# A change to a kernel

A Trainium2 kernel in raw Bass. Each change is traced through the code before it is run; then its result is given, and at the end why.

## The inputs

The reference program's inputs, by name, type and shape:

~~~text
L0_attn_X: float32 [4, 1024, 256]
L0_attn_Wq: float32 [256, 256]
L0_attn_Wk: float32 [256, 256]
L0_attn_Wv: float32 [256, 256]
L0_attn_Wo: float32 [256, 256]
L0_ffn_SU_ug: float32 [256]
L0_ffn_SU_dp: float32 [1024]
L0_ffn_Wscale_ug: float32 [2048]
L0_ffn_Wscale_dp: float32 [256]
L0_ffn_W_up: float32 [1024, 256]
L0_ffn_W_gate: float32 [1024, 256]
L0_ffn_W_down: float32 [256, 1024]
~~~

## The kernel

This version passes the check below. Parts that the changes do not touch are left out, as marked.

~~~python
import concourse.bass as bass
from concourse import mybir
from contextlib import ExitStack
F32 = mybir.dt.float32
F32R = mybir.dt.float32r
BF16 = mybir.dt.bfloat16
ALU = mybir.AluOpType
ACT = mybir.ActivationFunctionType
AX = mybir.AxisListType
P = 128
B, T, D, H, DH = (4, 1024, 256, 16, 16)
INTER = 1024
SCALE = DH ** (-0.5)
EPS = 1e-05
CH = 512
NTOK = B * T
NCHUNK = NTOK // CH
QC = T // CH
TPC = CH // P
DC = D // P
IB = INTER // P
TB = T // P
HG = 4
NG = H // HG
NU = B * NG
NPAIR = HG // 2
SLOT = 64
ROWS = 3 * DH
IMAGES = 2 * DH
VW = 2 * DH
HALF = DH // 2
# ... lines 32 to 34 left out
LAST = NCHUNK - 1
TILES = []
for i in range(TB):
# ... lines 38 to 67 left out
ORDER = (3, 4, 5, 0, 6, 1, 7, 2)
FFN_ORDER = (4, 0, 1, 2, 3, 5, 6, 7)
# ... lines 70 to 73 left out
for n in range(NEARLY + 1):
    todo = gates_and_ups(n) + downs(n)
    for k, numbers in ((2 * n + 1, (0, 0, 4, 4)), (2 * n + 2, (4, 4, 0, 0)), (2 * n + 3, (4, 4))):
        if k >= NCHUNK:
# ... lines 78 to 91 left out
for k in range(NCHUNK):
    for place, turn in enumerate((('Q', k), ('K', k), ('X', k + 1), ('V', k))):
        sequence += [turn] if turn != ('X', NCHUNK) else []
# ... lines 95 to 117 left out
LATE_HALVES = ((PV_BANK, slice(0, CH // 2)), (5, slice(CH // 2, CH)))
END = round_of(NU - 1, 0)
FIN = ((LAST - 1, slice(0, CH)), (LAST, slice(0, CH // 2)), (LAST, slice(CH // 2, CH)))
CHAIN = [{'load': -3, 'recip': -2, 'keep': -1, 'spread': 0, 'scale': 1, 'high': 2, 'low': 2, 'more': 3, 'piece': 5,
          'sum': 5, 'out': 6},
         {'load': 5, 'recip': 6, 'keep': 7, 'spread': 8, 'scale': 9, 'high': 10, 'low': 10, 'more': 11, 'piece': 12,
# ... lines 124 to 129 left out
for what, later in (('load', -2), ('recip', -1), ('keep', -1), ('spread', 0), ('scale', 1), ('high', 2), ('low', 2)):
    chain_at[END + later, what] = LAST - 1
for what, later in (('load', 1), ('recip', 1), ('keep', 2), ('spread', 2), ('scale', 2), ('high', 3), ('low', 3)):
    chain_at[END + later, what] = LAST
groups_of = lambda ch: NG - 1 if ch >= LAST - 1 else NG
rows_of = lambda ch, o: HG * DH * min(NG // DC, groups_of(ch) - NG // DC * o)
# ... lines 136 to 158 left out
for n in range(NEARLY, NCHUNK):
    todo += [j for j in left_over if j[0] != 'down'] if n == NEARLY else gates_and_ups(n)
    turns = [('turn', n + 1, d) for d in range(DC)] if n + 1 < NCHUNK else []
# ... lines 162 to 230 left out
        for late, to in ((late_act, acts), (late_dve, dves)):
# ... lines 232 to 314 left out
    give(('divide', LAST, m), PAIR_B[m - 1:m])
for o in range(DC):
    bank_of['piece', LAST, o, 1] = PAIR_A[o]
    give(('piece', LAST, o, 1), (PAIR_A[o],))
    bank_of['piece', LAST, o, 2] = LATE_HALVES[o][0]
HID_AT = 16512
WUG_AT = 69248
NA, NUP = (3, 2)
QK_LOADS = 8
class Shared:
    def __init__(self, nc, ctx):
        sb = lambda name, shape, dt=F32: ctx.enter_context(nc.sbuf_tensor(name, shape, dt))
        sem = lambda name: ctx.enter_context(nc.semaphore(name))
        self.raw = sb('raw', [P, 2 * IB * CH])
        self.hid_hi = nc.alloc_sbuf_tensor_at('hid_hi', [P, IB, CH], F32R, offset=HID_AT)
# ... lines 330 to 335 stand in the diff
        self.k_s = [sb('k_s0', [P, QC, NPAIR, CH], F32R)]
        self.wug_hi = sb('wug_hi', [P, DC, 2 * INTER], F32R)
        self.wug_lo = sb('wug_lo', [P, DC, 2 * INTER], F32R)
        self.late = nc.alloc_sbuf_tensor_at('late', [P, 5 * DC, CH], F32, offset=WUG_AT)
        self.wd_hi = sb('wd_hi', [P, IB, D], F32R)
        self.wd_lo = sb('wd_lo', [P, IB, D], F32R)
        self.xh = sb('xh1', [P, DC, CH], F32R)
        self.xl = sb('xl1', [P, DC, CH], F32R)
        self.a_sb = sb('a_sb', [P, NA, CH])
        self.u_sb = sb('u_sb', [P, NUP, CH])
        self.y_sb = sb('y_sb', [P, DC, CH])
        self.half_gate = sb('half_gate', [P, IB])
        self.half_both = sb('half_both', [P, IB])
        self.half_down = sb('half_down', [P, DC])
        self.rstd = sb('rstd', [P, NCHUNK, TPC])
        self.shift_x = sb('shift_x', [P, NCHUNK, TPC])
        self.qk_out = [sem(f'qk_out{i}') for i in range(2)]
        self.v_out = [sem(f'v_out{i}') for i in range(2)]
        self.qk_in = [[sem(f'qk_in{i}{h}') for h in range(QC)] for i in range(2)]
        self.gate_ok, self.up_ok, self.t_ok, self.a_ok, self.u_ok = (
            sem('gate_ok'), sem('up_ok'), sem('t_ok'), sem('a_ok'), sem('u_ok'))
        self.hid_ok, self.hh_ok, self.hl_ok, self.down_ok = (sem('hid_ok'), sem('hh_ok'), sem('hl_ok'), sem('down_ok'))
        self.ty_ok, self.y_ok = (sem('ty_ok'), sem('y_ok'))
        self.y_out = [sem(f'y_out{o}') for o in range(DC)]
def load_qk(eng, scr, q, k, v, half, done):
    b, g = divmod(v, NG)
    for which, dst, lead, tail in ((0, q, DH, 0), (1, k, 0, IMAGES)):
        for e in range(2):
            for row, n in ((SLOT * e + lead, IMAGES), (SLOT * e + tail, DH)):
                src = scr['qk'][which, b, half, 0:n, g, e, :, :]
                eng.dma_start(dst[row:row + n, half, :, :].bitcast(F32), src).then_inc(done, 16)
def ffn_features(pe, ps, sh, bank, ib, first_col, done):
    cols = slice(first_col + ib * P, first_col + (ib + 1) * P)
    terms = [(w, a, d) for d in range(DC)
             for w, a in ((sh.wug_hi, sh.xh), (sh.wug_hi, sh.xl), (sh.wug_lo, sh.xh))]
    for m, (w, a, d) in enumerate(terms):
        last = pe.matmul(ps[:, bank, :], w[:, d, cols], a[:, d, :], start=m == 0, stop=m == len(terms) - 1)
    last.then_inc(done, 1)
def ffn_down(pe, ps, sh, bank, n, o, q):
    per = IB // QUARTERS
    pe.wait_ge(sh.hl_ok, nth_hid(n, per * (q + 1)))
    cols = slice(o * P, (o + 1) * P)
# ... lines 378 to 382 left out
def gate_tanh(act, ps, sh, bank, n, ib):
# ... lines 384 to 387 left out
    act.activation(sh.a_sb[:, m % NA, :], ps[:, bank, :], ACT.Tanh, scale=sh.half_gate[:, ib:ib + 1]).then_inc(sh.t_ok, 1)
def take_up(act, ps, sh, bank, n, ib):
# ... lines 390 to 393 left out
    act.mul(sh.u_sb[:, m % NUP, :], ps[:, bank, :], sh.half_both[:, ib:ib + 1]).then_inc(sh.u_ok, 1)
def outer_tanh(act, ps, sh, bank, n, o):
# ... lines 396 to 398 left out
    act.activation(sh.y_sb[:, o, :], ps[:, bank, :], ACT.Tanh, scale=sh.half_down[:, o:o + 1]).then_inc(sh.ty_ok, 1)
# ... lines 400 to 426 left out
def first_block(nc, ps, io, scr, sh):
# ... lines 428 to 430 left out
    with ctx:
        sb = lambda name, shape, dt=F32: ctx.enter_context(nc.sbuf_tensor(name, shape, dt))
        sem = lambda name: ctx.enter_context(nc.semaphore(name))
# ... lines 434 to 444 left out
        wqkv = sb('wqkv_raw', [P, DC, 3 * D])
        wqkv_hi = sb('wqkv_hi', [P, DC, 3 * D], F32R)
        wqkv_lo = sb('wqkv_lo', [P, DC, 3 * D], F32R)
        wd = sh.raw[:, 0:2 * IB * D].rearrange('p (s i n) -> p s i n', s=2, i=IB)
        wug = sh.raw[:, 2 * IB * D:].rearrange('p (s d n) -> p s d n', s=NUG, d=DC)
        x_sb = sb('x_sb', [P, 2, TPC, D])
# ... lines 451 to 459 left out
        v_st = sb('v_st', [P, 2, NG, 2, HG * DH])
# ... lines 461 to 466 left out
        ones_ok, ident_ok, ones_set = (sem('ones_ok'), sem('ident_ok'), sem('ones_set'))
# ... lines 468 to 479 left out
        halves = (slice(0, TPC // 2), slice(TPC // 2, TPC))
# ... lines 481 to 487 left out
        def _(eng):
            def load_table(half):
                cols = slice(half * CH, (half + 1) * CH)
                eng.dma_start(table[:, :, cols], io['table'][:, :, cols]).then_inc(table_in[half], 16)
            def store_kinds(k, which):
                b, half = divmod(ORDER[k], QC)
                for n in range(4):
                    if n == 0:
                        eng.wait_ge(kind_hi_ok[which], k + 1)
                    if n == 2:
                        eng.wait_ge(kind_lo_ok[which], k + 1)
                    dst = scr['qk'][which, b, half, n * HALF:(n + 1) * HALF, :, :, :, :]
                    eng.dma_start(dst.rearrange('r g e x t -> (r g e x) t'),
                                  kinds[which][:, n, :].bitcast(F32)).then_inc(sh.qk_out[which], 16)
# ... lines 502 to 520 left out
            for k in range(NCHUNK):
                if k:
                    store_kinds(k - 1, 1)
                if k + 2 < NCHUNK:
# ... lines 525 to 527 left out
                if k == 6:
                    eng.wait_ge(ones_set, 1)
                    for which in range(2):
                        eng.wait_ge(sh.qk_out[which], 16 * 4 * 6)
                    for half in range(QC):
                        load_qk(eng, scr, sh.q_s[0], sh.k_s[0], 0, half, sh.qk_in[0][half])
# ... lines 534 to 542 left out
        def _(pool):
# ... lines 544 to 549 left out
            def rotate(c, which):
                pool.wait_ge(turned, 2 * c + which + 1)
                r = rot[which]
                pool.tensor_tensor(r[:, 0, 0, :], r[:, 0, 0, :], r[:, 0, 1, :], op=ALU.subtract)
                pool.tensor_tensor(r[:, 1, 0, :], r[:, 1, 0, :], r[:, 1, 1, :], op=ALU.add).then_inc(rot_ok[which], 1)
            def queries_low(c):
                pool.wait_ge(kind_hi_ok[0], c + 1)
                pool.wait_ge(rot_ok[0], c + 1)
                pool.tensor_tensor(kinds[0][:, 2:4, :], rot[0][:, :, 0, :], kinds[0][:, 0:2, :].bitcast(F32),
                                   op=ALU.subtract).then_inc(kind_lo_ok[0], 1)
            def fold_down(stage):
                step = 1 << stage
                pool.wait_ge(d_in, 16)
                if stage:
                    pool.wait_ge(d_fold, stage)
                src, dst = (wd[:, i].rearrange('p (a two b) n -> p a two b n', two=2, b=step)
                            for i in (stage % 2, 1 - stage % 2))
                for o, op in ((0, ALU.add), (1, ALU.subtract)):
# ... lines 568 to 573 stand in the diff
            pool.memset(sh.tri[:, :], 0.0).then_inc(ones_ok, 1)
            pool.wait_ge(ones_ok, 1)
            pool.affine_select(out=sh.ident[:, :], in_=sh.ident[:, :], compare_op=ALU.not_equal, fill=1.0, base=0,
                               pattern=[[-1, P]], channel_multiplier=1).then_inc(ident_ok, 1)
            pool.affine_select(out=sh.tri[:, CH - P:CH], in_=sh.tri[:, CH - P:CH], compare_op=ALU.is_ge, fill=NEG,
                               base=0, pattern=[[-1, P]], channel_multiplier=1)
            rsqrt(0)
            pool.affine_select(out=sh.mask[:, :], in_=sh.mask[:, :], compare_op=ALU.is_ge, fill=NEG, base=SLOT,
                               pattern=[[-1, 2 * P]], channel_multiplier=1)
            pool.affine_select(out=sh.one_hot[:, :], in_=sh.one_hot[:, :], compare_op=ALU.not_equal, fill=1.0, base=SLOT,
                               pattern=[[-1, 2 * P]], channel_multiplier=1)
            pool.wait_ge(wq_hi, 2)
            pool.tensor_tensor(wqkv_lo[:, :, 2 * D:], wqkv[:, :, 2 * D:], wqkv_hi[:, :, 2 * D:].bitcast(F32),
                               op=ALU.subtract).then_inc(wv_ok, 1)
            rsqrt(1)
# ... lines 589 to 591 left out
            for k in range(NCHUNK):
                for place in range(PLACES):
                    if place == 0:
                        rotate(k, 0)
                    if place == 2 and k + 2 < NCHUNK:
# ... lines 597 to 608 left out
                if k == 2:
                    pool.memset(sh.q_s[0][:, :, :, :].bitcast(F32), 0.0)
                    pool.memset(sh.k_s[0][:, :, :, :].bitcast(F32), 1.0).then_inc(ones_set, 1)
        @block.tensor
        def _(pe):
# ... lines 614 to 632 left out
            def transposes(c):
# ... lines 634 to 636 left out
                for d in range(DC):
                    for t in range(TPC):
                        last = pe.transpose(ps[:, bank + d, t * P:(t + 1) * P], x_sb[:, c % 2, t, d * P:(d + 1) * P],
                                            sh.ident[:, :])
                last.then_inc(xt_ok, 1)
            def features(c, which):
                turn = ('QK'[which], c)
# ... lines 644 to 646 left out
                for o in range(DC):
                    cols = slice((2 * which + o) * P, (2 * which + o + 1) * P)
# ... lines 649 to 654 left out
            def values(c):
# ... lines 656 to 658 left out
                for n in range(2):
                    for t in range(2):
                        tok = slice((2 * n + t) * P, (2 * n + t + 1) * P)
                        terms = [(a, w, d) for d in range(DC)
                                 for a, w in ((xh[par], wqkv_hi), (xh[par], wqkv_lo), (xl[par], wqkv_hi))]
                        for m, (a, w, d) in enumerate(terms):
                            last = pe.matmul(ps[:, bank + n, t * D:(t + 1) * D], a[:, d, tok], w[:, d, 2 * D:],
# ... lines 666 to 708 left out
            for k in range(NCHUNK):
# ... lines 710 to 720 left out
                if k + 1 < NCHUNK:
# ... lines 722 to 731 left out
        def _(act):
            def normalise(c):
                act.wait_ge(x_in[c % 2], 32 * (c // 2 + 1))
                act.wait_ge(centred, c + 1)
                for t in range(TPC):
                    last = act.activation(x_sb[:, c % 2, t, :], x_sb[:, c % 2, t, :], ACT.Identity,
                                          bias=sh.shift_x[:, ORDER[c], t:t + 1],
                                          scale=sh.rstd[:, ORDER[c], t:t + 1])
                last.then_inc(xn_ok, 1)
            def take_xh(c):
# ... lines 742 to 748 left out
                act.copy(xh[c % 2][:, :, :], ps[:, bank:bank + 2, :]).then_inc(xh_ok, 1)
            def kinds_high(c, which):
                act.wait_ge(rot_ok[which], c + 1)
                if c:
                    act.wait_ge(sh.qk_out[which], 16 * 4 * c)
                act.copy(kinds[which][:, 0:2, :], rot[which][:, :, 0, :]).then_inc(kind_hi_ok[which], 1)
            def take_v(c, n):
# ... lines 756 to 758 left out
                act.copy(v_st[:, n], ps[:, pair_at['V', c] + n, :].rearrange(
                    'p (t g n) -> p g t n', t=2, g=NG)).then_inc(v_taken, 1)
            def weights_high(i):
# ... lines 762 to 764 left out
                if i < NUG:
                    for o in range(DC):
                        cols = slice(UG_PARTS[i] * PART, (UG_PARTS[i] + 1) * PART)
                        last = act.mul(sh.wug_hi[:, o, cols], ps[:, bank + o, :], su_ug_s[:, o:o + 1])
                else:
                    for k in range(4):
                        ib = 4 * (i - NUG) + k
                        last = act.mul(sh.wd_hi[:, ib, :], ps[:, bank + k // 2, k % 2 * D:(k % 2 + 1) * D],
# ... lines 773 to 777 left out
            act.dma_start(wqkv[:, :, 0:2 * D], src[:, :, 0:2 * D]).then_inc(qkv_in[0], 16)
            act.dma_start(wqkv[:, :, 2 * D:], src[:, :, 2 * D:]).then_inc(qkv_in[1], 16)
            act.dma_start(wd[:, 0], io['wd'].rearrange('(c p) n -> p c n', p=P)).then_inc(d_in, 16)
            act.wait_ge(zeros_ok, 1)
            act.copy(table_set[:, :], zeros[:, 0:1])
            normalise(0)
            act.wait_ge(qkv_in[0], 16)
            act.copy(wqkv_hi[:, :, 0:2 * D], wqkv[:, :, 0:2 * D]).then_inc(wq_hi, 1)
# ... lines 786 to 789 left out
            act.copy(wqkv_hi[:, :, 2 * D:], wqkv[:, :, 2 * D:]).then_inc(wq_hi, 1)
# ... lines 791 to 793 left out
            def hidden_high(n, ib):
# ... lines 795 to 797 left out
                act.copy(sh.hid_hi[:, ib, :], sh.a_sb[:, nth_hid(n, ib) % NA, :]).then_inc(sh.hh_ok, 1)
# ... lines 799 to 811 left out
            for k in range(NCHUNK):
                if k:
                    kinds_high(k - 1, 1)
                if k + 1 < NCHUNK:
# ... lines 816 to 820 left out
                if k + 1 < NCHUNK:
# ... lines 822 to 830 left out
        def _(dve):
# ... lines 832 to 852 left out
            def turn(c, which):
                bank = pair_at['QK'[which], c]
                half = ORDER[c] % QC
                pos = slice(half * CH, (half + 1) * CH)
                dve.wait_ge(table_in[half], 16)
                dve.wait_ge(qk_ok, 2 * c + which + 1)
                if c:
                    dve.wait_ge(kind_lo_ok[which], c)
                dve.tensor_tensor(rot[which][:, 0], ps[:, bank:bank + 2, :], table[:, 0:2, pos], op=ALU.mult)
                dve.tensor_tensor(rot[which][:, 1], ps[:, bank:bank + 2, :], table[:, 1:3, pos],
                                  op=ALU.mult).then_inc(turned, 1)
            def kinds_low(c, which):
                dve.wait_ge(kind_hi_ok[which], c + 1)
                dve.tensor_tensor(kinds[which][:, 2:4, :], rot[which][:, :, 0, :], kinds[which][:, 0:2, :].bitcast(F32),
                                  op=ALU.subtract).then_inc(kind_lo_ok[which], 1)
# ... lines 868 to 873 left out
            def weights_low(i):
                bank = pair_at['W', i]
                dve.wait_ge(w_hi, i + 1)
                if i < NUG:
                    for o in range(DC):
                        cols = slice(UG_PARTS[i] * PART, (UG_PARTS[i] + 1) * PART)
                        last = dve.scalar_tensor_tensor(sh.wug_lo[:, o, cols], ps[:, bank + o, :], su_ug_s[:, o:o + 1],
                                                        sh.wug_hi[:, o, cols].bitcast(F32), ALU.mult, ALU.subtract)
                else:
                    for k in range(4):
                        ib = 4 * (i - NUG) + k
                        last = dve.scalar_tensor_tensor(sh.wd_lo[:, ib, :], ps[:, bank + k // 2, k % 2 * D:(k % 2 + 1) * D],
# ... lines 886 to 888 left out
            def weights_rest():
                dve.wait_ge(wq_hi, 1)
                dve.tensor_tensor(wqkv_lo[:, :, 0:2 * D], wqkv[:, :, 0:2 * D], wqkv_hi[:, :, 0:2 * D].bitcast(F32),
# ... lines 892 to 905 left out
            dve.tensor_scalar_mul(su_ug_s[:, :], su_ug[:, :], float(D) ** (-0.5)).then_inc(scale_ok, 1)
# ... lines 907 to 918 left out
            for k in range(NCHUNK):
# ... lines 920 to 925 left out
                if k + 1 < NCHUNK:
                    take_xl(k + 1)
                if k + 2 < NCHUNK:
# ... lines 929 to 937 left out
def second_block(nc, ps, io, scr, sh):
# ... lines 939 to 942 left out
    with ctx:
        sb = lambda name, shape, dt=F32: ctx.enter_context(nc.sbuf_tensor(name, shape, dt))
        sem = lambda name: ctx.enter_context(nc.semaphore(name))
        q_s = sh.q_s + [sb('q_s1', [P, QC, NPAIR, CH], F32R)]
        k_s = sh.k_s + [sb('k_s1', [P, QC, NPAIR, CH], F32R)]
        v_raw = sb('v_raw', [P, TB, HG * DH])
        v_ones = [sb(f'v_ones{i}', [P, TB, HG, VW]) for i in range(2)]
        wo_hi = sb('wo_hi', [P, DC, D], F32R)
        wo_lo = sb('wo_lo', [P, DC, D], F32R)
        shift = sb('shift', [HG * TPC, 2, QC, P], F32R)
        mx = sb('mx', [P, 2, 3, HG, TPC])
        mx_high = sb('mx_high', [P, 2, HG, TPC])
        probs = sb('probs', [P, 2, NPAIR, 2, CH])
        o_raw = [sb(f'o_raw{c}', [P, CH]) for c in range(QC)]
        x_sb = sb('x_ffn', [P, TPC, D])
# ... lines 958 to 964 left out
        wo = res[:, :, 0:D]
        wo_end = res[:, 0, D:2 * D]
        end_hi = sb('end_hi', [P, D], F32R)
        end_lo = sb('end_lo', [P, D], F32R)
        to_rows = sb('to_rows', [P, P])
        fin_hi, fin_lo = (q_s[0][:, half, :, :] for half in range(2))
        late = lambda m: sh.late[:, DC * m:DC * (m + 1), :]
        weights_low = sh.wug_lo[:, :, :].rearrange('p d (s n) -> p (d s) n', n=CH)
        spread_of = lambda ch: late(2) if ch == LAST else spread[:, :, :]
        heads_of = lambda ch: late(3) if ch == LAST else late(4) if ch == LAST - 1 else o_in[:, :, :]
        high_of = lambda ch: weights_low[:, DC:2 * DC, :] if ch == LAST else o_hi[:, :, :]
        low_of = lambda ch: weights_low[:, 2 * DC:3 * DC, :] if ch == LAST else o_lo[:, :, :]
        rest = sh.late[:, 0:2 * DC, :].rearrange('p (s o) n -> p s o n', s=2)
        gate_of = lambda ch, o: (sh.y_sb[:, o, :] if ch == LAST else rest[:, 0, o, :] if ch == LAST - 1
                                 else spread[:, o, :])
        x_of = lambda ch, o: (rest[:, 1, o, :] if ch == LAST
                              else x_sb[:, 2 * o:2 * o + 2, :].rearrange('p t d -> p (t d)') if ch == LAST - 1
                              else o_in[:, o, :])
# ... lines 983 to 989 stand in the diff
        scored, exp_ok, cut, pv_ok, o_taken = (
            sem('scored'), sem('exp_ok'), sem('cut'), sem('pv_ok'), sem('o_taken'))
        v_in, v_set = (sem('v_in'), sem('v_set'))
        o_out = [[sem(f'o_out{c}{i}') for i in range(2)] for c in range(QC)]
        x_in, xn_ok, xt_ok, xh_ok, xl_ok = (sem('xb_in'), sem('xbn_ok'), sem('xbt_ok'), sem('xbh_ok'), sem('xbl_ok'))
        sums_in, heads_in, spread_in, more_in, inv_out = (
            [sem(f'{name}{i}') for i in range(2)] for name in ('sums_in', 'heads_in', 'spread_in', 'more_in', 'inv_out'))
        inv_ok, scaled, high, low = (sem('inv_ok'), sem('scaled'), sem('o_high'), sem('o_low'))
        early_low = sem('early_low')
        piece_ok, gated_ok, res_ok = (sem('piece_ok'), sem('gated_ok'), sem('res_ok'))
        res_out = [sem(f'res_out{o}') for o in range(DC)]
        zero_ok, end_in, rows_ok, rest_in = (sem('zero_ok'), sem('end_in'), sem('rows_ok'), sem('rest_in'))
        sums_ok, inverted, divided, fin_high, fin_low = (
            sem('sums_ok'), sem('inverted'), sem('divided'), sem('fin_high'), sem('fin_low'))
        last_ok = [sem(f'last_ok{i}') for i in range(2)]
        block = ctx.enter_context(nc.Block())
        ups = lambda z: sorted([j for j, at in pool_round.items() if at == z], key=lambda j: nth_hid(*j[1:])) if z >= 0 else [
            j for j in jobs_in(LAST, PLACES - 1) if j[0] == 'up']
        nth_x = lambda n: n - NEARLY - 1
        def heads_stored(eng, u, c):
            b, g = divmod(u, NG)
            eng.wait_ge(o_out[c][b % 2], 16 * (NG * (b // 2) + g + 1))
        end_bank = lambda m, o: bank_of['piece', LAST, o, m] if m else bank_of['piece', LAST - 1, o]
        def add_last_x(eng, m, o):
            cols = FIN[m][1]
            eng.wait_ge(gated_ok, DC * (LAST + m - 1) + o + 1)
            eng.wait_ge(rest_in, 48)
            eng.tensor_tensor(res_of(LAST, o)[:, cols], res_of(LAST, o)[:, cols], x_of(LAST, o)[:, cols],
                              op=ALU.add).then_inc(last_ok[m - 1], 1)
        @block.sync
        def _(eng):
            def load_unit(v, half):
# ... lines 1022 to 1027 stand in the diff
                b, g = divmod(v, NG)
                eng.dma_start(v_raw[:, :, :], scr['v'][b, g]).then_inc(v_in, 16)
            def load_rows(v, c):
                eng.wait_ge(shift_ok, QC * v + c + 1)
                for e in range(2):
                    row = SLOT * e + ROWS
                    heads = slice(NPAIR * TPC * e, NPAIR * TPC * (e + 1))
                    eng.dma_start(q_s[v % 2][row:row + 1, c, :, :].bitcast(F32),
                                  shift[heads, v % 2, c, :].bitcast(F32)).then_inc(row_in[c][v % 2], 16)
            def store_heads(u, c):
                b, g = divmod(u, NG)
                eng.wait_ge(o_taken, QC * u + c + 1)
                eng.dma_start(scr['heads'][QC * b + c, g], o_raw[c][:, :]).then_inc(o_out[c][b % 2], 16)
            def load_x(n):
                if nth_x(n):
                    eng.wait_ge(xt_ok, DC * nth_x(n))
                eng.dma_start(x_sb[:, :, :], x_d[FFN_ORDER[n]]).then_inc(x_in, 16)
            def load_heads(ch):
# ... lines 1046 to 1048 left out
                heads = scr['heads'][ch, 0:n].rearrange('g (h r) n -> g h r n', h=HG)
                if ch >= LAST - 1:
                    eng.wait_ge(sh.gate_ok, IB * NCHUNK)
                    eng.wait_ge(sh.up_ok, IB * NCHUNK)
                elif ch:
                    eng.wait_ge(res_ok, DC * ch)
                src = heads[:, :, DH, :].rearrange('g h (k n) -> (g h) k n', n=SUMS)
                eng.dma_start(sums[0:n * P // NG, ch % 2], src).then_inc(sums_in[ch % 2], 16)
                for o in range(DC):
                    src = heads[NG // DC * o:min(NG // DC * (o + 1), n), :, 0:DH, :].rearrange('g h r n -> (g h) r n')
                    eng.dma_start(heads_of(ch)[0:rows_of(ch, o), o, :], src).then_inc(heads_in[ch % 2], 16)
            def keep_inverse(ch):
                eng.wait_ge(inv_ok, ch + 1)
                n = groups_of(ch)
                eng.dma_start(scr['inv'][ch, 0:HG * n].rearrange('h (k n) -> (h k) n', n=SUMS),
                              inverse[0:n * P // NG, ch % 2]).then_inc(inv_out[ch % 2], 16)
            def spread_inverse(ch):
# ... lines 1066 to 1068 left out
                for o in range(DC):
                    heads = rows_of(ch, o) // DH
                    src = scr['inv'][ch, H // DC * o:H // DC * o + heads, :].rearrange('h (one n) -> h one n', one=1)
                    eng.dma_start(spread_of(ch)[0:rows_of(ch, o), o, :],
                                  src.to_broadcast([heads, DH, CH])).then_inc(spread_in[ch % 2], 16)
            def load_rest():
                eng.wait_ge(sh.gate_ok, IB * NCHUNK)
                eng.wait_ge(sh.up_ok, IB * NCHUNK)
# ... lines 1077 to 1085 left out
                for o in range(DC):
                    eng.wait_ge(sh.y_out[o], 16 * (NTH_FFN[ch] + 1))
                eng.dma_start(spread_of(ch), scr['gate'][ch].rearrange('o p n -> p o n')).then_inc(more_in[ch % 2], 16)
                eng.dma_start(heads_of(ch), xt_d[ch]).then_inc(more_in[ch % 2], 16)
            def store_out(ch, o):
                eng.wait_ge(res_ok, DC * ch + o + 1)
                eng.dma_start(out_d[ch, o], res_of(ch, o)).then_inc(res_out[o], 16)
            def store_last(m, o):
                eng.wait_ge(last_ok[m - 1], o + 1)
                cols = FIN[m][1]
                eng.dma_start(out_d[LAST, o][:, cols], res_of(LAST, o)[:, cols]).then_inc(res_out[o], 16)
            load_x(NEARLY + 1)
            for which in range(2):
                eng.wait_ge(sh.qk_out[which], 16 * 4 * NCHUNK)
                eng.wait_ge(sh.v_out[which], 16 * NCHUNK)
# ... lines 1101 to 1107 stand in the diff
                    load_unit(v, 1)
                if r == 1:
                    if 2 <= v < NU:
                        store_heads(v - 2, 1)
                    if v < NU:
                        load_v(v)
                if z == 0:
                    eng.dma_start(wo, io['wo'].rearrange('(c p) n -> p c n', p=P)).then_inc(wo_in, 16)
                if z == 1:
                    eng.wait_ge(zero_ok, 1)
                    for h in range(HG):
                        row = DH * (HG * (NG - 1) + h)
                        eng.dma_start(wo_end[VW * h:VW * h + DH, :], io['wo'][row:row + DH, :]).then_inc(end_in, 16)
                if r == 2 and 1 <= v < NU:
                    store_heads(v - 1, 0)
# ... lines 1123 to 1148 left out
                for n in range(NEARLY + 2, NCHUNK):
# ... lines 1150 to 1156 left out
            for o in range(DC):
                eng.wait_ge(res_out[o], 16 * (NCHUNK + 1))
        @block.gpsimd
        def _(pool):
            def cut_ahead(u, s, p):
                if not diagonal(s):
                    return
                pool.wait_ge(exp_ok, NPAIR * nth_step(u, s) + p + 1)
                n = len(STEPS[s][1])
                if n == 1:
                    part = probs[:, nth_step(u, s) % 2, p, :, 0:P]
                    pattern = [[0, 2], [1, P]]
                else:
                    part = probs[:, nth_step(u, s) % 2, p].rearrange('p e (x n) -> p e x n', x=n)[:, :, :, 0:P]
                    pattern = [[0, 2], [0, n], [1, P]]
                pool.affine_select(out=part, in_=part, compare_op=ALU.is_ge, fill=0.0, base=0, pattern=pattern,
                                   channel_multiplier=-1).then_inc(cut, 1)
            def hidden_high(n, ib):
                wait_hidden(pool, sh, n, ib)
# ... lines 1176 to 1181 stand in the diff
                                 v_raw[:, :, :].rearrange('p t (h d) -> p t h d', d=DH)).then_inc(v_set, 1)
            def scale_heads(ch):
                pool.wait_ge(heads_in[ch % 2], 16 * DC * (ch // 2 + 1))
                pool.wait_ge(spread_in[ch % 2], 16 * DC * (ch // 2 + 1))
                for rows, o in parts_of(ch):
                    last = pool.tensor_tensor(heads_of(ch)[rows, o], heads_of(ch)[rows, o], spread_of(ch)[rows, o],
                                              op=ALU.mult)
                last.then_inc(scaled, 1)
            def low_part(ch):
                pool.wait_ge(high, ch + 1)
                pool.wait_ge(scaled, ch + 1)
                for rows, o in parts_of(ch):
                    last = pool.tensor_tensor(low_of(ch)[rows, o], heads_of(ch)[rows, o],
                                              high_of(ch)[rows, o].bitcast(F32), op=ALU.subtract)
                last.then_inc(low, 1)
            def add_x(ch, o):
                pool.wait_ge(gated_ok, DC * ch + o + 1)
                if ch == LAST - 1:
                    pool.wait_ge(rest_in, 48)
# ... lines 1201 to 1215 stand in the diff
                if now:
                    for p in range(NPAIR):
                        cut_ahead(*now, p)
                for j in ups(z - 1):
                    hidden(pool, sh, *j[1:])
                    if z - 1 >= NR - 1:
                        hidden_high(*j[1:])
                if now:
# ... lines 1224 to 1231 stand in the diff
                    take_values(v)
                if at(z, 'low') is not None and at(z, 'low') < LAST - 1:
                    low_part(at(z, 'low'))
                if at(z, 'scale') is not None and at(z, 'scale') < LAST:
                    scale_heads(at(z, 'scale'))
                if at(z, 'sum') is not None:
                    for o in range(DC):
                        add_x(at(z, 'sum'), o)
            for o in range(DC):
                add_x(LAST - 1, o)
            pool.wait_ge(fin_high, 2)
            pool.wait_ge(divided, 2)
            pool.tensor_tensor(fin_lo[:, LAST % QC, FIN[1][1]], o_raw[LAST % QC][:, FIN[1][1]],
                               fin_hi[:, LAST % QC, FIN[1][1]].bitcast(F32), op=ALU.subtract).then_inc(early_low, 1)
            for o in range(DC):
                add_last_x(pool, 1, o)
        @block.tensor
        def _(pe):
# ... lines 1250 to 1269 left out
            def max_tile(v, k):
                i, part, w, pairs = TILES[k]
                banks = pair_of['tile', v, k]
                q, keys = (q_s[v % 2], k_s[v % 2])
# ... lines 1274 to 1277 left out
                for n, p in enumerate(pairs):
                    for e in range(2):
                        rows = slice(SLOT * e, SLOT * e + ROWS)
                        last = pe.matmul(ps[:, banks[e], n * w:(n + 1) * w],
                                         q[rows, i // TPC, p, i % TPC * P:(i % TPC + 1) * P],
                                         keys[rows, part, p, 0:w], start=n == 0, stop=not masked)
                if masked:
                    for late in range(2):
                        for e in range(2):
                            rows = slice(SLOT * e, SLOT * (e + 1))
                            cols = slice(SLOT * (e + 1 - late), SLOT * (e + 1 - late) + P)
                            out = ps[:, banks[e], 0:2 * w].rearrange('p (x k) -> p x k', x=2)[:, :, w - P:w]
                            rhs = sh.mask[rows, cols].rearrange('p (one k) -> p one k', one=1).to_broadcast([SLOT, 2, P])
                            last = pe.matmul(out, sh.one_hot[rows, cols], rhs, start=False, stop=late == 1)
                last.then_inc(tile_ok, 1)
            def scores(u, s, p):
                c, js = STEPS[s]
# ... lines 1295 to 1300 stand in the diff
                        rows = slice(SLOT * e, SLOT * (e + 1))
                        last = pe.matmul(ps[:, banks[e], col:col + w],
                                         k_s[u % 2][rows, j // TPC, p, j % TPC * P:(j % TPC + 1) * P],
                                         q_s[u % 2][rows, c, p, q0:CH], start=True, stop=True)
                last.then_inc(scored, 1)
            def weigh(u, s):
                c, js = STEPS[s]
                pe.wait_ge(exp_ok, NPAIR * (nth_step(u, s) + 1))
                if diagonal(s):
                    pe.wait_ge(cut, NPAIR * (NDIAG * u + DIAG_TO[s]))
                if s == 0:
                    pe.wait_ge(v_set, u + 1)
                if js[0] == 0 and QC * u + c:
                    pe.wait_ge(o_taken, QC * u + c)
                in_halves = u == NU - 1 and c == QC - 1
                if in_halves and js[0] == 0:
                    wait_banks(('late heads', u, c))
                for j, col, q0, w in key_blocks(s):
                    for bank, queries in LATE_HALVES if in_halves else ((PV_BANK, slice(0, CH)),):
                        lo = max(q0, queries.start)
                        ends = min(TPC * c + queries.stop // P, TB) - 1
                        for h in range(HG if lo < queries.stop else 0):
                            last = pe.matmul(ps[VW * h:VW * (h + 1), bank, lo:queries.stop], v_ones[u % 2][:, j, h, :],
# ... lines 1324 to 1327 left out
            def rows_up(v, c):
# ... lines 1329 to 1334 left out
                pe.transpose(ps[0:TPC * HG, bank_of['rows', v, c], 0:P], m.rearrange('p h t -> p (h t)'),
                             sh.ident[:, :]).then_inc(mt_ok, 1)
            def turn_x(n, d):
                wait_banks(('turn', n, d))
                pe.wait_ge(xn_ok, TPC * (nth_x(n) + 1))
                for t in range(TPC):
                    last = pe.transpose(ps[:, bank_of['turn', n, d], t * P:(t + 1) * P], x_sb[:, t, d * P:(d + 1) * P],
                                        sh.ident[:, :])
                last.then_inc(xt_ok, 1)
            def piece(ch, o, m=0):
                turn, queries = (('piece', ch, o, m), FIN[m][1]) if ch == LAST else (('piece', ch, o), slice(0, CH))
# ... lines 1346 to 1351 left out
                if ch == 0:
                    pe.wait_ge(wo_ok, 1)
                cols = slice(o * P, (o + 1) * P)
# ... lines 1355 to 1357 left out
                for n, (w, a, d) in enumerate(terms):
                    rows = slice(0, rows_of(ch, d))
# ... lines 1360 to 1363 left out
            def end_piece(m, o):
# ... lines 1365 to 1371 left out
                cols = slice(o * P, (o + 1) * P)
# ... lines 1373 to 1377 left out
            def sums_to_rows(m):
# ... lines 1379 to 1381 left out
                pe.wait_ge(rows_ok, 1)
                pe.matmul(ps[:, bank_of['divide', ch, m], queries], to_rows[:, :], o_raw[ch % QC][:, queries], start=True,
# ... lines 1384 to 1430 left out
        def _(act):
            def exponentials(u, s, p):
# ... lines 1433 to 1437 left out
                bank = pair_of['scores', u, s, p][0]
                act.activation(probs[:, n % 2, p, :, 0:w], ps[:, bank:bank + 2, 0:w], ACT.Exp,
                               scale=SCALE).then_inc(exp_ok, 1)
            def take_shift(v, c):
                act.wait_ge(mt_ok, QC * v + c + 1)
                if v >= 2:
                    act.wait_ge(row_in[c][v % 2], 32 * (v // 2))
                act.mul(shift[:, v % 2, c, :], ps[0:TPC * HG, bank_of['rows', v, c], 0:P], -1.0).then_inc(shift_ok, 1)
            def normalise(n, t):
                if t == 0:
                    act.wait_ge(x_in, 16 * (nth_x(n) + 1))
                act.activation(x_sb[:, t, :], x_sb[:, t, :], ACT.Identity, bias=sh.shift_x[:, FFN_ORDER[n], t:t + 1],
                               scale=sh.rstd[:, FFN_ORDER[n], t:t + 1]).then_inc(xn_ok, 1)
            def normalise_at(z):
                for n in range(NEARLY + 1, NCHUNK):
# ... lines 1453 to 1458 stand in the diff
                act.wait_ge(sh.up_ok, IB * n)
                act.copy(sh.xh[:, d, :], ps[:, bank_of['turn', n, d], :]).then_inc(xh_ok, 1)
            def hidden_high(n, ib):
                wait_hidden(act, sh, n, ib)
                act.copy(sh.hid_hi[:, ib, :], sh.a_sb[:, nth_hid(n, ib) % NA, :]).then_inc(sh.hh_ok, 1)
            def take_last_heads(m):
                act.wait_ge(pv_ok, NS * NU - 2 + m)
                bank, queries = LATE_HALVES[m - 1]
                if m == 1:
                    heads_stored(act, NU - 2, 1)
                act.copy(o_raw[1][:, queries], ps[:, bank, queries]).then_inc(o_taken, 1)
            def take_heads(u, c):
                act.wait_ge(pv_ok, NS * u + (C0_STEPS if c == 0 else NS))
                if u:
                    heads_stored(act, u - 1, c)
                act.copy(o_raw[c][:, :], ps[:, PV_BANK, :]).then_inc(o_taken, 1)
            def high_part(ch):
                act.wait_ge(scaled, ch + 1)
                act.copy(high_of(ch), heads_of(ch)).then_inc(high, 1)
            def end_high(m):
                ch, queries = FIN[m]
                act.wait_ge(divided, m + 1)
                act.copy(fin_hi[:, ch % QC, queries], o_raw[ch % QC][:, queries]).then_inc(fin_high, 1)
# ... lines 1482 to 1494 left out
            for z in range(NROUND):
                u, r = (z // NR - 1, z % NR)
                now = steps_at(z)
                if z < NR:
                    normalise_at(z)
                    for j in ups(z - 1):
                        hidden_high(*j[1:])
                n_scores = 0
                for m, what in enumerate(act_of[z]):
                    if what[0] == 'scores':
                        exponentials(*what[1:])
                        n_scores += 1
                        if n_scores == 2 and at(z, 'high') is not None and at(z, 'high') < LAST - 1:
                            high_part(at(z, 'high'))
                    elif what[0] == 'heads':
# ... lines 1510 to 1515 stand in the diff
                    act.wait_ge(end_in, 16 * HG)
                    act.copy(end_hi[:, :], wo_end).then_inc(wo_high, 1)
                if z >= NR:
                    normalise_at(z)
            for m in (1, 2):
                take_last_heads(m)
            for m in (1, 2):
                end_high(m)
        @block.vector
        def _(dve):
            def read_tile(v, k):
                i, part, w, pairs = TILES[k]
                banks = pair_of['tile', v, k]
                kind = 0 if i < TPC else 1 + part
                if k == 0 and v >= 2:
# ... lines 1531 to 1553 left out
            def invert(ch):
# ... lines 1555 to 1557 left out
                rows = slice(0, groups_of(ch) * P // NG)
# ... lines 1559 to 1569 left out
            def gate_last(m, o):
# ... lines 1571 to 1573 left out
                dve.wait_ge(sh.y_ok, DC * NCHUNK)
# ... lines 1575 to 1626 left out
                    gated_part(dve, ps, sh, bank_of[j], n, m)
                elif kind == 'down' and ends_turn(j):
                    outer_gate(dve, ps, sh, bank_of['down', n, m], n, m)
                elif kind == 'piece' and n < LAST - 1:
                    gate_piece(n, m)
                elif kind == 'divide':
                    divide(0)
            for z in range(NROUND):
                if z == END + 2:
                    take_heads()
                    high_part(LAST - 1)
                    invert(LAST)
                    low_part(LAST - 1)
                for n, what in enumerate(dve_of[z]):
                    if what[0] == 'tile':
# ... lines 1642 to 1651 stand in the diff
                    dve.tensor_tensor(end_lo[:, :], wo_end, end_hi[:, :].bitcast(F32), op=ALU.subtract).then_inc(wo_ok, 1)
                if at(z, 'recip') is not None and at(z, 'recip') < LAST:
                    invert(at(z, 'recip'))
                if z == END + 3:
                    end_high(0)
                    end_low(0)
                    scale_heads(LAST)
                    high_part(LAST)
                    low_part(LAST)
            for o in range(DC):
                gate_piece(LAST - 1, o)
            divide(1)
            divide(2)
            end_low(2)
            for m in (1, 2):
# ... lines 1667 to 1670 left out
def build(nc, io):
    scr = {
        'qk': nc.dram_tensor('scr_qk', (2, B, QC, IMAGES, NG, 2, NPAIR, CH), F32).ap(),
        'v': nc.dram_tensor('scr_v', (B, NG, P, TB, HG * DH), F32).ap(),
        'gate': nc.dram_tensor('scr_gate', (NCHUNK, DC, P, CH), F32).ap(),
        'heads': nc.dram_tensor('scr_heads', (NCHUNK, NG, P, CH), F32).ap(),
        'inv': nc.dram_tensor('scr_inv', (NCHUNK, H, CH), F32).ap(),
# ... lines 1678 to 1683 left out
def kernel(L0_attn_X, L0_attn_Wq, L0_attn_Wk, L0_attn_Wv, L0_attn_Wo, L0_ffn_SU_ug, L0_ffn_SU_dp, L0_ffn_Wscale_ug,
# ... lines 1685 to 1690 left out
    x = lay(L0_attn_X).reshape(NTOK, D)
# ... lines 1692 to 1694 left out
    theta = np.float32(10000.0) ** (np.float32(-2.0) * np.arange(DH // 2, dtype=np.float32) / np.float32(DH))
    angles = np.arange(T, dtype=np.float32)[:, None] * theta[None, :].astype(np.float32)
    cos, sin = (np.tile(f(angles).astype(np.float32).T, (H, 1)) for f in (np.cos, np.sin))
    order = np.arange(P).reshape(NG, NPAIR, 2, DH // 2).transpose(3, 0, 2, 1).ravel()
# ... lines 1699 to 1715 left out
    io['out'] = nc.dram_tensor('out_t', (D, NTOK), F32, kind='ExternalOutput').ap()
    build(nc, io)
    r = run_bass_kernel_spmd(nc, [{'in_' + n: a for n, a in arrays.items()}], core_ids=[0])
    return np.ascontiguousarray(r.results[0]['out_t'].T).reshape(B, T, D)
~~~

## The check

Each version is built for the chip and then run in the instruction-level simulator with its race detector on. The run must end, and the outputs must be finite and agree with the reference within bounds. A version can fail by a data race, a semaphore race, a deadlock, NaN or inf, wrong values, a read of memory that it has not written, or a refusal by the build. The simulator fills memory that was never written with NaN and refuses most reads of bytes that still belong to an earlier tile.

## Change 1, to the kernel above

~~~diff
--- before.py
+++ after.py
@@ -330,6 +330,7 @@
         self.hid_lo = nc.alloc_sbuf_tensor_at('hid_lo', [P, IB, CH], F32R, offset=HID_AT + 4 * IB * CH)
         self.ident = sb('ident', [P, P])
         self.tri = sb('tri', [P, CH])
+        self.one = sb('one', [P, 1])
         self.one_hot = sb('one_hot', [P, 2 * P], BF16)
         self.mask = sb('mask', [P, 2 * P], BF16)
         self.q_s = [sb('q_s0', [P, QC, NPAIR, CH], F32R)]
@@ -568,6 +569,7 @@
                     last = pool.tensor_tensor(dst[:, :, o], src[:, :, 0], src[:, :, 1], op=op)
                 last.then_inc(d_fold, 1)
             pool.memset(minus_half[:, :], -0.5)
+            pool.memset(sh.one[:, :], 1.0)
             pool.memset(sh.ident[:, :], 0.0)
             pool.memset(sh.one_hot[:, :], 0.0)
             pool.memset(sh.mask[:, :], 0.0)
@@ -983,7 +985,7 @@
         res_of = lambda ch, o: spread[:, o, :] if ch == LAST else res[:, o, :]
         parts_of = lambda ch: ([(slice(0, P), slice(0, DC))] if ch < LAST - 1
                                else [(slice(0, rows_of(ch, o)), slice(o, o + 1)) for o in range(DC)])
-        ones_set, wo_in, wo_high, wo_ok = (sem('ones1_set'), sem('wo_in'), sem('wo_high'), sem('wo_ok'))
+        ones_in, ones_set, wo_in, wo_high, wo_ok = (sem('ones1_in'), sem('v_ones_set'), sem('wo_in'), sem('wo_high'), sem('wo_ok'))
         row_in = [[sem(f'row_in{c}{i}') for i in range(2)] for c in range(QC)]
         tile_ok, tile_read, high_ok, mt_ok, shift_ok = (
             sem('tile_ok'), sem('tile_read'), sem('high_ok'), sem('mt_ok'), sem('shift_ok'))
@@ -1022,6 +1024,14 @@
                 if v >= 2:
                     eng.wait_ge(scored, NPAIR * nth_step(v - 2, 6 if half == 0 else NS - 1) + NPAIR)
                 load_qk(eng, scr, q_s[v % 2], k_s[v % 2], v, half, sh.qk_in[v % 2][half])
+            def copy_unused_rows():
+                for e in range(2):
+                    q_rows = slice(SLOT * e + ROWS + 1, SLOT * (e + 1))
+                    k_rows = slice(SLOT * e + ROWS, SLOT * (e + 1))
+                    eng.dma_start(q_s[1][q_rows, :, :, :].bitcast(F32),
+                                  q_s[0][q_rows, :, :, :].bitcast(F32)).then_inc(ones_in, 16)
+                    eng.dma_start(k_s[1][k_rows, :, :, :].bitcast(F32),
+                                  k_s[0][k_rows, :, :, :].bitcast(F32)).then_inc(ones_in, 16)
             def load_v(v):
                 if v:
                     eng.wait_ge(v_set, v)
@@ -1101,7 +1111,7 @@
             for z in range(NROUND):
                 v, r = divmod(z, NR)
                 if z == 1:
-                    eng.wait_ge(ones_set, 1)
+                    copy_unused_rows()
                     for half in range(QC):
                         load_unit(1, half)
                 if r == 0 and 2 <= v < NU:
@@ -1176,6 +1186,8 @@
                 pool.tensor_copy(sh.hid_hi[:, ib, :], sh.a_sb[:, nth_hid(n, ib) % NA, :]).then_inc(sh.hh_ok, 1)
             def take_values(v):
                 pool.wait_ge(v_in, 16 * (v + 1))
+                if v == 0:
+                    pool.wait_ge(ones_set, 1)
                 if v >= 2:
                     pool.wait_ge(pv_ok, NS * (v - 1))
                 pool.tensor_copy(v_ones[v % 2][:, :, :, 0:DH],
@@ -1201,15 +1213,6 @@
                 else:
                     pool.wait_ge(more_in[ch % 2], 32 * (ch // 2 + 1))
                 pool.tensor_tensor(res[:, o, :], res[:, o, :], x_of(ch, o), op=ALU.add).then_inc(res_ok, 1)
-            def constants():
-                for i in range(2):
-                    pool.memset(v_ones[i][:, :, :, :], 1.0)
-                for which in range(2):
-                    pool.wait_ge(sh.qk_out[which], 16 * 4 * NCHUNK)
-                pool.memset(wo_end, 0.0).then_inc(zero_ok, 1)
-                of_head = sh.ident[:, :].rearrange('p (h r) -> p h r', r=VW)[:, :, DH:DH + 1]
-                pool.tensor_copy(to_rows[:, :].rearrange('p (h r) -> p h r', r=VW),
-                                 of_head.to_broadcast([P, HG, VW])).then_inc(rows_ok, 1)
             for z in range(NROUND):
                 v, r = divmod(z, NR)
                 now = steps_at(z)
@@ -1224,8 +1227,6 @@
                     cut_ahead(now[0], now[1] + 1, 0)
                 for j in ups(z - 1):
                     hidden_low(pool, sh, *j[1:])
-                if z == 0:
-                    constants()
                 if now:
                     cut_ahead(now[0], now[1] + 1, 1)
                 if r == 2 and v < NU:
@@ -1295,6 +1296,8 @@
                 banks = pair_of['scores', u, s, p]
                 if p == 0 and s in (0, C0_STEPS):
                     pe.wait_ge(row_in[c][u % 2], 32 * (u // 2 + 1))
+                if u == 1 and s == 0 and p == 0:
+                    pe.wait_ge(ones_in, 64)
                 wait_banks(('scores', u, s, p))
                 for j, col, q0, w in key_blocks(s):
                     for e in range(2):
@@ -1453,6 +1456,18 @@
                     for t in range(TPC):
                         if z == max(1, job_round['turn', n, 0] - TPC + t):
                             normalise(n, t)
+            def constants():
+                every = sh.ident[:, :].rearrange('p (one n) -> p one n', one=1)
+                for i in range(2):
+                    last = act.activation(v_ones[i][:, :, :, :].rearrange('p t h d -> p t (h d)'),
+                                          every.to_broadcast([P, TB, P]), ACT.Identity, bias=sh.one[:, :], scale=0.0)
+                last.then_inc(ones_set, 1)
+                for which in range(2):
+                    act.wait_ge(sh.qk_out[which], 16 * 4 * NCHUNK)
+                act.mul(wo_end.rearrange('p (t n) -> p t n', n=P), every.to_broadcast([P, D // P, P]), 0.0).then_inc(zero_ok, 1)
+                of_head = sh.ident[:, :].rearrange('p (h r) -> p h r', r=VW)[:, :, DH:DH + 1]
+                act.copy(to_rows[:, :].rearrange('p (h r) -> p h r', r=VW),
+                         of_head.to_broadcast([P, HG, VW])).then_inc(rows_ok, 1)
             def take_xh(n, d):
                 act.wait_ge(xt_ok, DC * nth_x(n) + d + 1)
                 act.wait_ge(sh.gate_ok, IB * n)
@@ -1510,6 +1525,8 @@
                         take_heads(*what[1:])
                     else:
                         job(what)
+                if z == 0:
+                    constants()
                 if z == NR:
                     act.wait_ge(wo_in, 16)
                     act.copy(wo_hi[:, :, :], wo)
@@ -1642,10 +1659,6 @@
                         read_tile(*what[1:])
                     else:
                         job(what)
-                    if z == 0 and n == 1:
-                        dve.memset(q_s[1][:, :, :, :].bitcast(F32), 0.0)
-                    if z == 0 and n == 3:
-                        dve.memset(k_s[1][:, :, :, :].bitcast(F32), 1.0).then_inc(ones_set, 1)
                 if z == NR:
                     dve.wait_ge(wo_high, 1)
                     dve.tensor_tensor(wo_lo[:, :, :], wo, wo_hi[:, :, :].bitcast(F32), op=ALU.subtract)
~~~

### Trace

1. Hunks in order.
 - `Shared`: new `one` [P, 1] F32 between `tri` and `one_hot`.
 - First block, Pool: `memset(sh.one, 1.0)` before the `ident` memset.
 - Second block semaphores: new `ones_in`; `ones_set` renamed to `v_ones_set`.
 - Sync: new `copy_unused_rows`, four SBUF-to-SBUF DMAs from `q_s[0]`/`k_s[0]` to `q_s[1]`/`k_s[1]`, 16 each on `ones_in`; at `z == 1` it replaces `wait_ge(ones_set, 1)`.
 - Pool: `take_values(0)` waits `ones_set` for 1; `constants` leaves Pool.
 - PE: `scores(1, 0, 0)` waits `ones_in` for 64.
 - ACT: `constants` writes `v_ones`, `wo_end`, `to_rows` after the jobs of round 0.
 - DVE: both memsets of `q_s[1]` and `k_s[1]` go.

2. Is every row of `q_s[1]` and `k_s[1]` still written before it is read? ROWS = 48 and SLOT = 64. `load_qk` for q writes rows 16..47 and 0..15 of each slot; for k it writes 0..31 and 32..47. `load_rows` writes q row 48 (112 for e = 1). The copy writes q rows 49..63 and 113..127, and k rows 48..63 and 112..127. All 64 rows of both slots are covered, over both halves, both pairs and all 512 columns. `max_tile` reads only `SLOT * e` to `+ ROWS`, rows 0..47, so its missing `ones_in` wait does no harm. `scores` reads all 64 rows and has the wait.

3. Is the wait count right and placed first? Two trips of `e` with two DMAs of 16 give 64, and 64 is the full sum, so no partial fill can satisfy it. The wait sits at `u == 1 and s == 0 and p == 0`, the first score step of unit 1 by index; later units on the same buffers follow on the same PE queue. Later `load_qk` and `load_rows` calls never touch the copied rows.

4. Does the copy's source hold its values? Pool writes zeros to `q_s[0]` and then ones to `k_s[0]` at first-block `k == 2`, with `then_inc(ones_set, 1)`. Sync itself ran `eng.wait_ge(ones_set, 1)` at `k == 6`. Since then `load_qk` writes rows 0..47 and `load_rows(0, c)` row 48 of q, which the copy avoids by `ROWS + 1`. For k, row 48 is copied and nobody rewrites it. PE only reads these rows. The sources are therefore ordered by a wait on the issuing queue.

5. The removed sync wait also separated the DVE memset from `load_unit(1, half)`. With the memset gone, nothing on DVE writes those rows. The destinations reuse first-block memory; `eng.wait_ge(sh.qk_out[which], 16 * 4 * NCHUNK)` and the `v_out` wait precede the round loop on sync and close outgoing stores. Engine accesses of the first block are separated, if at all, by the boundary of the two Blocks, whose code is not printed; `load_x(NEARLY + 1)` already writes `x_sb` before any wait there, so no new dependency is demonstrated.

6. ACT `constants`, shapes. `every` is [P, 1, 128], broadcast to [P, 8, 128]; `v_ones[i]` as `p t (h d)` is [P, 8, 4·32 = 128]. `wo_end` has 256 columns, viewed [P, 2, 128], against `[P, D // P, P]` = [P, 2, 128]. `to_rows` is [P, 4, 32] against `of_head` [P, 4, 1] broadcast. ScalarE evaluates `func(scale * in + bias)` and accepts a [P, 1] pointer bias with an immediate scale, as the Trainium skill's ScalarE page states. With `ident` finite, Identity gives 0·x + 1 = 1, and the `mul` gives 0. No NaN can enter, since `ident` is written, not inherited.

7. Are `ident` and `sh.one` written before ACT reads them? Pool memsets `one`, then `ident`, later `affine_select(...).then_inc(ident_ok, 1)`. ACT's first-block work takes transposed data that PE made with `ident` and signals by `xt_ok`. The PE side's `ident_ok` wait is left out, but all eight first-block chunks stand between.

8. `ones_set`, `zero_ok`, `rows_ok`. `ones_set` is incremented once, by the second activation on ACT's FIFO, after the first wrote `v_ones[0]`. Pool waits for it in `take_values(0)` at `z == 2`, `r == 2`; `take_values(1)` follows on Pool. PE sees both through `v_set`. `zero_ok` still reaches 1 before sync's four `wo_end` loads, and `rows_ok` still reaches 1 for `sums_to_rows`. Each has one producer.

9. Deadlock? ACT stops after round 0's jobs on `qk_out` = 512, which first-block stores supply; sync's own preamble awaits the same totals. Sync at `z == 1` then awaits `zero_ok`, and the stores have already been issued by then. Nothing ACT needs for that lies after sync's `z == 1`. Pool loses its `qk_out` waits; its next writes to reused space are `v_ones` (ordered by `ones_set`), and `probs`, written first by ACT after its own wait. No cycle appears.

10. The new tensor moves later addresses, while `HID_AT` and `WUG_AT` are literals. If `raw` starts at 16512: raw 32768 gives 49280; `ident` 512, 49792; `tri` 2048, 51840; `one_hot` and `mask` 512 each, 52864; `q_s0` and `k_s0` 8192 each, 69248 = `WUG_AT`. So before, `late` began exactly at `wug_hi`. `raw` precedes `one`, so `HID_AT` still fits. `wug_hi` moves up by 4 bytes or by its padded size (32, say), and `late` now starts in the last bytes of `k_s0`.

11. Does that overlap bite? At the upper end, `late` is 20480 bytes and ends at 89728, while `weights_low` block 2 starts at 89728 plus the shift, so no collision there. At the lower end, block 0 columns 0.. of `late` share bytes with `k_s0[:, 1, 1, ...]`, its last key columns. Block 0 is `rest[:, 0, 0]`, written by `load_rest`; `late(2)`, `late(3)` and `late(4)` lie higher. `k_s0` is last read by unit 14's scores with j = 7.

12. Is `load_rest` after those reads? Its printed waits are `gate_ok` and `up_ok`, and its remaining lines and call place are left out. Its consumers, among them `gate_piece(LAST - 1, o)` on DVE and `add_x(LAST - 1, o)` on Pool, run after the round loop. If the call follows sync's storing of unit 14's second heads, `o_taken` orders it after all of unit 14's scores, and the overlap is dead memory. A call around END - 2 would be a race with PE. The printed lines show no such call.

13. Space grows by tens of bytes at most, and the full total cannot be formed because both blocks hide allocations. `Shared` itself carries no address assertion.

14. Weighing: the explicit changes close by row cover, counts and order. The remaining risk is the shifted `WUG_AT` overlay: a race if `load_rest` is early, or a build refusal if a hidden check ties the literal. The riskiest new access is the unit-1 score read of copied rows, closed by `pe.wait_ge(ones_in, 64)`. A pass is the likelier forecast, with the overlay as a real reservation.

Verdict before the run: it passes the check (chance of passing: 62 in 100).

### Result

The version read memory that it had not written, or went out of bounds.

~~~text
RuntimeError: Attempt to read data for sbuf tensor k_s0 (id: 15) accessed memory that's potentially conflicting with
  - late_51 (line 340, 
~~~

## Trying a fix

Steps 10 and 11 found it: `self.one`, allocated before `k_s0`, pushes that tensor past literal `WUG_AT`, where `late` (line 340, `late_51`) begins. The cut message names that overlap. Allocating `one` after `shift_x` restores both overlay bases; raising `WUG_AT` would need the padding.

~~~diff
--- before.py
+++ after.py
@@ -331,5 +331,4 @@
         self.ident = sb('ident', [P, P])
         self.tri = sb('tri', [P, CH])
-        self.one = sb('one', [P, 1])
         self.one_hot = sb('one_hot', [P, 2 * P], BF16)
         self.mask = sb('mask', [P, 2 * P], BF16)
@@ -351,4 +350,5 @@
         self.rstd = sb('rstd', [P, NCHUNK, TPC])
         self.shift_x = sb('shift_x', [P, NCHUNK, TPC])
+        self.one = sb('one', [P, 1])
         self.qk_out = [sem(f'qk_out{i}') for i in range(2)]
         self.v_out = [sem(f'v_out{i}') for i in range(2)]
~~~

`k_s0` should again end at 69248, so `late` covers only the `wug` tensors it was laid over. The space total is that of the failing version, which already reached a read in the simulator. Later block tensors still shift, and a left-out literal address could depend on them. A race hidden behind this stop, around ACT's constants or the four row copies, is the other risk. Both look smaller than the chance of a pass. Chance of passing: 83 in 100.

The patched version passed the check.

The run confirms that the placement of `one` was the fault and that the whole patched version passes; it was not run on a chip. The patch cures the overlap and gives up no part of the change. The try's "restores both overlay bases" is false: `raw` precedes `one`, so only the base at `WUG_AT` was disturbed. ACT's constants and the row copies passed together with the rest; no run tested either alone.

## Why change 1 failed

The check refuses most reads of bytes that still belong to another tile, as its description gives it, and the message shows such a read. Overlap alone is allowed: the passing kernel lays `late` over `wug_hi`. Before the change, allocation sizes alone kept `late` clear of the key tensor. Harm on a chip was not run: it needs a write to the first block of `late` before the last use of those bytes, and the message shows that in the simulator a write through `late` came before a read of `k_s0`.

The trace in hindsight. Step 10 found the true cause: "`late` now starts in the last bytes of `k_s0`". Steps 12 and 14 then played it down. Step 12 treated the overlap as a question of timing between `load_rest` and the scores of unit 14. That question was fair, but the call place of `load_rest` is not printed, so the safe order was never shown; the absence of a printed early call was let stand for it.

Step 14 ranked the overlap below a pass. The literal, the sum in step 10 and an order that could not be shown made a failure the likelier forecast.

Step 11 names the last reader of those bytes. `copy_unused_rows` is an earlier one: it reads `k_s[0][k_rows, :, :, :]`, every column, including the last ones. Step 4 checked that source for its values, not against `late`. The patched version keeps that copy and passes.

The sums in steps 10 and 11 recount correctly; the start of `raw` at 16512, which they assume, is not printed. Step 13 looked for an address assertion in `Shared`; the simulator needed none.

To carry over. When a tensor is added to a sequence of allocations that also holds tensors at literal offsets, such as `alloc_sbuf_tensor_at(..., offset=WUG_AT)`, recompute which tensors each literal now overlaps. Treat a new overlap with a tensor that is still read as a likely failure of this check, unless the code shows that its last read comes before the first write through the other tensor.
